# A change to a kernel

A Trainium2 kernel in raw Bass. Each change is traced through the code before it is run; then its result is given, and at the end why.

## The inputs

The reference program's inputs, by name, type and shape:

~~~text
x: float32 [4, 1024, 256]
ctx_1024: float32 [4, 154, 256]
fside_BxSxS2_0: float32 [4, 1024, 154]
L0_attn_cons_vec: float32 [16]
L0_attn_Wq: float32 [256, 256]
L0_attn_bq: float32 [256]
L0_attn_Wk: float32 [256, 256]
L0_attn_bk: float32 [256]
L0_attn_Wv: float32 [256, 256]
L0_attn_bv: float32 [256]
L0_attn_cg_W: float32 [256, 16]
L0_attn_cg_b: float32 [16]
L0_attn_am_W: float32 [16, 16]
L0_attn_am_b: float32 [16]
L0_attn_ca_Win: float32 [256, 768]
L0_attn_ca_bin: float32 [768]
L0_attn_ca_Wout: float32 [256, 256]
L0_attn_ca_bout: float32 [256]
L0_attn_mc_Win: float32 [256, 768]
L0_attn_mc_bin: float32 [768]
L0_attn_mc_Wout: float32 [256, 256]
L0_attn_mc_bout: float32 [256]
L0_attn_Wo: float32 [256, 256]
L0_attn_bo: float32 [256]
L0_xattn_Wq: float32 [256, 256]
L0_xattn_bq: float32 [256]
L0_xattn_Wk: float32 [256, 256]
L0_xattn_bk: float32 [256]
L0_xattn_Wv: float32 [256, 256]
L0_xattn_bv: float32 [256]
L0_xattn_Wo: float32 [256, 256]
L0_xattn_bo: float32 [256]
L0_xattn_distance_scaling: float32 []
L0_ffn_gate_w: float32 [256, 8]
L0_ffn_w_gate: float32 [8, 256, 512]
L0_ffn_w_up: float32 [8, 256, 512]
L0_ffn_w_down: float32 [8, 512, 256]
L0_ffn_ws_gate: float32 [256, 512]
L0_ffn_ws_up: float32 [256, 512]
L0_ffn_ws_down: float32 [512, 256]
~~~

## The kernel

This version passes the check below. Parts that the changes do not touch are left out, as marked.

~~~python
from contextlib import ExitStack
import concourse.bass as bass
from concourse import mybir
F32 = mybir.dt.float32
FR = mybir.dt.float32r
U32 = mybir.dt.uint32
ALU = mybir.AluOpType
ACT = mybir.ActivationFunctionType
AX = mybir.AxisListType
P = 128
B = 4
S = 1024
H = 256
KH = H // P
TOK = B * S
CH = 512
NT = CH // P
CPB = S // CH
NCH = TOK // CH
NH = 16
HD = H // NH
GH = 4
NG = NH // GH
AH = 32
BH = 4
BHD = H // BH
KC = S // P
CAUSAL_W = 0.7
# ... lines 29 to 35 stand in the diff
FB = D // P
EPS = 1e-5
def mm3(pe, out, la, lb, ra, rb):
    steps = [(x, y) for k in range(len(la)) for x, y in ((la[k], ra[k]), (la[k], rb[k]), (lb[k], ra[k]))]
    for n, (x, y) in enumerate(steps):
        last = pe.matmul(out, x, y, start=(n == 0), stop=(n == len(steps) - 1))
    return last
def halves(t, *rest):
    return [t[(slice(None), k, *rest)] for k in range(KH)]
def column(v):
    return v.rearrange("(c p) -> p c", p=P)
def rows(v, n=P):
    return v.rearrange("(o n) -> o n", o=1).broadcast_to([n, v.shape[0]])
class Kit:
    def __init__(self, nc, stack, name):
        self.nc, self.stack, self.name = nc, stack, name
    def sb(self, name, shape, dt=F32):
        return self.stack.enter_context(self.nc.sbuf_tensor(f"{self.name}_{name}", shape, dt))
    def ps(self, name, shape, dt=F32):
        return self.stack.enter_context(self.nc.psum_tensor(f"{self.name}_{name}", shape, dt))
    def sem(self, name):
        return self.stack.enter_context(self.nc.semaphore(f"{self.name}_{name}"))
def identity_phase(nc, ident):
    with ExitStack() as stack:
        k = Kit(nc, stack, "id")
        ones = k.sem("ones")
        done = k.sem("done")
        block = stack.enter_context(nc.Block())
        @block.vector
        def _(dve):
            dve.memset(ident[:], 1.0).then_inc(ones, 1)
        @block.gpsimd
        def _(pool):
            pool.wait_ge(ones, 1)
            pool.affine_select(out=ident[:], in_=ident[:], compare_op=ALU.is_equal, fill=0.0, base=0,
                               pattern=[[-1, P]], channel_multiplier=1).then_inc(done, 1)
            pool.wait_ge(done, 1)
def input_projections(nc, A, scr, ident):
    with ExitStack() as stack:
        k = Kit(nc, stack, "in")
        Q0, K0, G0, CQ, CK, V0, CV = (n * H for n in range(7))
        NW = 7 * H
        raw, wa, wb = k.sb("raw", [P, KH, NW]), k.sb("wa", [P, KH, NW], FR), k.sb("wb", [P, KH, NW], FR)
        cg = k.sb("cg", [P, KH, NH])
        amr = k.sb("amr", [HD + 2, NH])
        am = k.sb("am", [HD + 2, H])
        cons = k.sb("cons", [HD + 2, 1])
        gbias = k.sb("gbias", [P, KH])
        bias = k.sb("bias", [P, 4, KH])
        vbias = k.sb("vbias", [P, 2 * H])
        xt = k.sb("xt", [P, NT, H])
        xa, xb = k.sb("xa", [P, CPB, KH, CH], FR), k.sb("xb", [P, CPB, KH, CH], FR)
        mod = k.sb("mod", [P, KH, CH])
        t = k.sb("t", [P, 4, CH])
        ab = k.sb("ab", [P, 4, 2, CH])
        v16 = k.sb("v16", [P, CPB, NT, NH, AH])
        v64 = k.sb("v64", [P, CPB, NT, H])
        psx = k.ps("psx", [P, KH, CH])
        pso = k.ps("pso", [P, 2, CH])
        psg = k.ps("psg", [P, KH])
        w_in, small_in, am_in, cons_in, x_in = (k.sem(n) for n in ("w_in", "small_in", "am_in", "cons_in", "x_in"))
        cg_done, wa_done, w_done, am_done, v_set, cons_set, g_ps, g_done = (
            k.sem(n) for n in ("cg_done", "wa_done", "w_done", "am_done", "v_set", "cons_set", "g_ps", "g_done"))
# ... lines 99 to 120 left out
        def _(sp):
# ... lines 122 to 142 left out
            with sp.Fori(0, B) as b:
                for hf in range(CPB):
# ... lines 145 to 155 left out
                    sp.dma_start(scr["cv"][bass.ds(b * S + hf * CH, CH)].rearrange("(t p) c -> p t c", p=P), v64[:, hf])\
# ... lines 157 to 175 left out
        def _(pe):
            pe.wait_ge(cons_in, 16)
            pe.wait_ge(am_done, 1)
            for j in range(KH):
                last = pe.matmul(psg[:, j:j + 1], am[:, j * P:(j + 1) * P], cons[:], start=True, stop=True)
            last.then_inc(g_ps, 1)
            def turn(i):
                pe.wait_ge(x_in, 16 * i + 16)
                pe.wait_ge(xb_done, i + 1)
                for kh in range(KH):
                    for tt in range(NT):
                        last = pe.transpose(psx[:, kh, tt * P:(tt + 1) * P], xt[:, tt, kh * P:(kh + 1) * P], ident[:])
                last.then_inc(xT_ps, 1)
            def chunk(i, hf, more):
                pe.wait_ge(xb_done, i + 2)
                la, lb = halves(xa[:, hf]), halves(xb[:, hf])
                for n in range(NB):
# ... lines 193 to 201 left out
                    if kinds[n] == "v":
                        tok = slice((n - NB + NT) * P, (n - NB + NT + 1) * P)
                        mm3(pe, pso[:, n % 2], [x[:, tok] for x in la], [x[:, tok] for x in lb],
                            halves(wa, slice(V0, V0 + 2 * H)), halves(wb, slice(V0, V0 + 2 * H))).then_inc(mm_done, 1)
                    else:
                        w = slice(wcol[n], wcol[n] + P)
# ... lines 208 to 246 left out
            for hf in range(CPB):
                chunk(NCH - CPB + hf, hf, 1 - hf)
        @block.vector
        def _(dve):
            dve.wait_ge(small_in, 16 * 7)
            dve.sem_inc(xb_done, 1)
            dve.sem_inc(ev_dve, 2)
            for kh in range(KH):
                dve.tensor_copy(raw[:, kh, G0:G0 + H].rearrange("p (h d) -> p h d", h=NH),
                                cg[:, kh].unsqueeze(2).broadcast_to([P, NH, HD])).then_inc(cg_done, 1)
            dve.wait_ge(am_in, 48)
            dve.tensor_copy(am[:].rearrange("p (h d) -> p h d", h=NH),
                            amr[:].unsqueeze(2).broadcast_to([HD + 2, NH, HD])).then_inc(am_done, 1)
            dve.wait_ge(w_in, 16 * 5)
            dve.wait_ge(cg_done, KH)
            dve.tensor_copy(wa[:], raw[:]).then_inc(wa_done, 1)
            dve.wait_ge(wa_done, 1)
            dve.tensor_tensor(wb[:], raw[:], wa[:].bitcast(F32), ALU.subtract).then_inc(w_done, 1)
            dve.wait_ge(g_ps, 1)
            dve.tensor_copy(gbias[:], psg[:]).then_inc(g_done, 1)
            dve.wait_ge(v_set, 2)
            def take(i, slot):
                dve.wait_ge(xa_done, i + 1)
                dve.tensor_tensor(xb[:, slot], psx[:], xa[:, slot].bitcast(F32), ALU.subtract).then_inc(xb_done, 1)
            take(0, 0)
            def chunk(b, hf, more):
                i = CPB * b + hf
                for n in range(NB):
                    if n == TURN and more:
                        take(i + 1, 1 - hf)
                    if kinds[n] == "mod":
                        continue
                    if kinds[n] == "q":
                        s, j = split.index(n), n // 2
                        dve.wait_ge(mm_done, NB * i + n + 1)
                        dve.wait_ge(ev_act, NA * i + nth[n - 1] + 1)
                        dve.wait_ge(b_done, NS * i + s + 1)
                        dve.scalar_tensor_tensor(out=t[:, s % 4], in0=pso[:, n % 2], scalar=bias[:, 0, j:j + 1],
                                                 in1=mod[:, j], op0=ALU.add, op1=ALU.mult).then_inc(ev_dve, 1)
                        dve.wait_ge(ev_dve, 2 + ND * i + nth[n] + 1)
                    if kinds[n] == "lin":
                        s = split.index(n)
                        dve.wait_ge(ev_act, NA * i + nth[n] + 1)
                    if kinds[n] != "v":
                        dve.wait_ge(part_out[s % 4], 16 * (NS // 4 * i + s // 4 + 1))
                        dve.tensor_copy(ab[:, s % 4, 0].bitcast(FR), t[:, s % 4]).then_inc(a_done, 1)
                        continue
                    tt = n - NB + NT
                    dve.wait_ge(mm_done, NB * i + n + 1)
                    if tt == 0:
                        dve.wait_ge(v_out[hf], VS * b + VS)
                    dve.tensor_tensor(v16[:, hf, tt, :, 0:HD], pso[:, n % 2, 0:H].rearrange("p (h d) -> p h d", h=NH),
                                      vbias[:, 0:H].rearrange("p (h d) -> p h d", h=NH), ALU.add)
                    dve.tensor_tensor(v64[:, hf, tt], pso[:, n % 2, H:2 * H], vbias[:, H:2 * H], ALU.add).then_inc(ev_dve, 1)
            with dve.Fori(0, B - 1) as b:
                for hf in range(CPB):
                    chunk(b, hf, True)
            for hf in range(CPB):
                chunk(B - 1, hf, hf == 0)
def attend_narrow(nc, scr, moved):
    with ExitStack() as stack:
        k = Kit(nc, stack, "an")
# ... lines 309 to 321 stand in the diff
        mneg, mturn = k.sb("mneg", [P, CPB, 32]), k.sb("mturn", [P, 32])
        mrows = k.sb("mrows", [P, CPB, 32], FR)
        pst = k.ps("pst", [P, 3, CH])
        psm = k.ps("psm", [P, 2, HALVES, CH])
        pacc = k.ps("pacc", [P, CH])
        filled, filled_first, mneg_set = k.sem("filled"), k.sem("filled_first"), k.sem("mneg_set")
        loaded = [k.sem(f"loaded{n}") for n in range(NG)]
        m_out, mrow_in = moved
        ev_out = [k.sem(f"ev_out{h}") for h in range(CPB)]
        mx_ready, mx_done, m_chain, m_ready, row_moved = (
            k.sem(n) for n in ("mx_ready", "mx_done", "m_chain", "m_ready", "row_moved"))
# ... lines 333 to 338 stand in the diff
        NM = len(mx_list)
        PER = NM // NSTEP
        bank = [n % 3 if n < NST - 1 else 1 for n in range(NST)]
# ... lines 342 to 347 stand in the diff
        @block.sync
        def _(sp):
            def load(G, slot, first):
# ... lines 351 to 363 stand in the diff
                    .then_inc(loaded[slot], 16)
            def store(G, qh):
                sp.wait_ge(acc_out, CPB * G + qh + 2)
                sp.dma_start(scr["craw"][bass.ds(G * P, P), qh * CH:(qh + 1) * CH], ev[:, qh]).then_inc(ev_out[qh], 16)
            def group(b, g, more, first):
                G = b * NG + g
                if more:
                    load(G + 2, (g + 2) % NG, first)
                for qh in range(CPB):
                    store(G, qh)
            for qh in range(CPB):
                sp.sem_inc(ev_out[qh], 16)
            load(0, 0, True)
            load(1, 1, True)
            for g in range(NG):
                group(0, g, True, g < 2)
            with sp.Fori(1, B - 1) as b:
                for g in range(NG):
                    group(b, g, True, False)
            for g in range(NG):
                group(B - 1, g, g < 2, False)
            for qh in range(CPB):
# ... lines 386 to 394 stand in the diff
                turned = scr["m"][hq].rearrange("(c b r) -> b c r", b=4, r=32)
                for q in range(4):
                    pool.dma_start(turned[q], mrows[32 * q:32 * q + GH * NT, hq].bitcast(F32)).then_inc(m_out[hq], 16)
                pool.wait_ge(m_out[hq], 64 * G + 64)
                pool.sem_inc(row_seen, 1)
                for h in range(HALVES):
                    row = h * HROW + DATA
                    pool.dma_start(qs[row:row + 1, slot, :, hq * CH:(hq + 1) * CH].bitcast(F32),
                                   scr["m"][hq:hq + 1].rearrange("o (j n) -> o j n", j=GH)).then_inc(mrow_in[slot][hq], 16)
                pool.wait_ge(mrow_in[slot][hq], 32 * uses + 32)
                pool.sem_inc(row_moved, 1)
            with pool.Fori(0, B) as b:
                for g in range(NG):
                    for hq in range(CPB):
                        max_row(b * NG + g, g, b, hq)
        @block.tensor
        def _(pe):
# ... lines 412 to 432 stand in the diff
                if kc == 0:
                    pe.wait_ge(acc_out, CPB * G + qh + 1)
                for j in range(GH):
                    last = pe.matmul(pacc[j * AH:(j + 1) * AH], vs[:, slot, kc, j * AH:(j + 1) * AH],
                                     probs[:, s % TURNS, j], start=(kc == 0), stop=(kc == KC - 1))
                last.then_inc(pv_done, 1)
            def step(b, g, s, before, more):
                G = b * NG + g
                qh, kc = divmod(s, KC)
                if kc == 0:
                    pe.wait_ge(mrow_in[g][qh], 32 * b + 32)
                ahead, n0 = units_of(s)
                late = before is not None and before[2] % KC == 0
                for j in range(GH):
                    scores(G, g, s, j)
                    if j == 1 and before is not None and not late:
                        values(*before)
                    if j % 2 == 0:
                        if ahead == 0:
                            unit(G, g, b, n0 + j // 2)
                        elif more:
                            unit(G + 1, (g + 1) % NG, b + (g + 1) // NG, n0 + j // 2)
                if late:
                    values(*before)
            def rest(b, g, more):
                G = b * NG + g
                for s in range(LAG, NSTEP):
                    step(b, g, s, (G, g, s - LAG), more)
            def border(b, g, more):
# ... lines 462 to 468 stand in the diff
                step(0, 0, s, None, True)
            with pe.Fori(0, B - 1) as b:
                for g in range(NG):
                    rest(b, g, True)
                    border(b, g, True)
            for g in range(NG):
                rest(B - 1, g, g < NG - 1)
                if g < NG - 1:
                    border(B - 1, g, g + 1 < NG - 1)
            for s in range(NSTEP - LAG, NSTEP):
                values(B * NG - 1, NG - 1, s)
        @block.scalar
        def _(act):
            def step(G, s):
                for j in range(GH):
                    act.wait_ge(st_ready, GH * (NSTEP * G + s) + j + 1)
                    if j == 0:
                        act.wait_ge(pv_done, PV0 + NSTEP * G + s - TURNS + 1)
                    act.activation(probs[:, s % TURNS, j], pst[:, bank[GH * s + j]], ACT.Exp,
                                   scale=HD ** -0.5).then_inc(exp_done, 1)
            def copy_out(G, qh):
                act.wait_ge(pv_done, PV0 + NSTEP * G + KC * (qh + 1))
                act.wait_ge(ev_out[qh], 16 * G + 16)
                act.activation(ev[:, qh], pacc[:], ACT.Copy).then_inc(acc_out, 1)
            def rest(G):
                for s in range(LAG, NSTEP):
                    step(G, s)
                    if s == KC - 1 + LAG:
                        copy_out(G, 0)
            def border(G):
                for s in range(LAG):
                    step(G + 1, s)
            act.sem_inc(exp_done, EXP0)
            act.sem_inc(acc_out, 1)
            for s in range(LAG):
                step(0, s)
            with act.Fori(0, B - 1) as b:
                for g in range(NG):
                    G = b * NG + g
                    rest(G)
                    border(G)
                    copy_out(G, 1)
            for g in range(NG):
                G = (B - 1) * NG + g
                rest(G)
                if g < NG - 1:
                    border(G)
                copy_out(G, 1)
        @block.vector
        def _(dve):
            def unit(G, n):
                hq, j, i = mx_list[n]
                dve.wait_ge(mx_ready, NM * G + n + 1)
                col = j * NT + i
                dve.tensor_reduce(mneg[:, hq, col:col + 1], psm[:, n % 2], AX.XY, ALU.max, negate=True).then_inc(mx_done, 1)
            def finish(G, hq, first):
                dve.wait_ge(mx_done, 2 + NM * G + (hq + 1) * NM // CPB)
                dve.transpose(mturn[:], mneg[:, hq]).then_inc(m_chain, 1)
                dve.wait_ge(m_chain, CPB * G + hq + 1)
                if not first:
                    dve.wait_ge(row_moved, CPB * (G - 1) + hq + 1)
                dve.tensor_copy(mrows[:, hq], mturn[:]).then_inc(m_ready, 1)
            def units(G, s, more, first):
                ahead, n0 = units_of(s)
                if ahead and not more:
                    return
                for n in range(n0, n0 + PER):
                    unit(G + ahead, n)
                    if n % (NM // CPB) == NM // CPB - 1:
                        finish(G + ahead, mx_list[n][0], first and not ahead)
            def group(b, g, more, first):
                for s in range(NSTEP):
# ... lines 541 to 548 stand in the diff
                if n % (NM // CPB) == NM // CPB - 1:
                    finish(0, mx_list[n][0], True)
            for g in range(NG):
                group(0, g, True, g == 0)
            with dve.Fori(1, B - 1) as b:
                for g in range(NG):
                    group(b, g, True, False)
            for g in range(NG):
                group(B - 1, g, g < NG - 1, False)
def attend_wide(nc, src, name):
    with ExitStack() as stack:
        k = Kit(nc, stack, name)
        HP = 2
        NP = BH // HP
        NSTEP = CPB * KC
        MROW = P - 1
        RING = 4
        ADD0 = RING
        ONES = 32
        PV0 = NSTEP * (NP - 1) + RING
        MAX_LOADS, LOADS = 4, 3
        qs, ks = k.sb("qs", [P, NP, 2, HP, S], FR), k.sb("ks", [P, NP, 2, HP, S], FR)
        vs = k.sb("vs", [P, NP, KC, HP * BHD])
        ones = k.sb("ones", [P, ONES])
        probs = k.sb("probs", [P, RING, HP, CH])
        sums = k.sb("sums", [P, CPB, HP, CH])
        ev, evd = k.sb("ev", [P, CPB, CH]), k.sb("evd", [HP * ONES, CPB, CH])
        m1 = k.sb("m1", [P, CPB, HP * NT])
        mneg, mturn = k.sb("mneg", [P, 32]), k.sb("mturn", [P, 32])
        mrows = k.sb("mrows", [P, CPB, 32], FR)
        pst = k.ps("pst", [P, HP, CH])
        psm = k.ps("psm", [P, 2, 2, CH])
        pacc = k.ps("pacc", [P, CH])
        pden = k.ps("pden", [P, CH])
        filled_q, filled_k, mneg_set = k.sem("filled_q"), k.sem("filled_k"), k.sem("mneg_set")
        loaded_max = [k.sem(f"loaded_max{n}") for n in range(NP)]
        loaded = [k.sem(f"loaded{n}") for n in range(NP)]
        mrow_in = [[k.sem(f"mrow_in{n}{h}") for h in range(CPB)] for n in range(NP)]
        m_out = [k.sem(f"m_out{h}") for h in range(CPB)]
        ev_out = [k.sem(f"ev_out{h}") for h in range(CPB)]
        ones_set = k.sem("ones_set")
        mx_ready, mx_done, m_chain, m_ready, row_moved = (
            k.sem(n) for n in ("mx_ready", "mx_done", "m_chain", "m_ready", "row_moved"))
        st_ready, exp_done, pv_done, acc_out, den_ready, den_out = (
            k.sem(n) for n in ("st_ready", "exp_done", "pv_done", "acc_out", "den_ready", "den_out"))
        sum_done = [k.sem(f"sum_done{j}") for j in range(HP)]
        mx_list = [(hq, j, i) for hq in range(CPB) for j in range(HP) for i in range(NT)]
        NM = len(mx_list)
        HALF = NM // CPB
        FROM = 6
        upto = [0 if s < FROM else 2 * -(-(s - FROM + 1) * NM // (NSTEP - FROM)) for s in range(NSTEP)]
        block = stack.enter_context(nc.Block())
        def adds_before(G, s):
            x = s - RING
            x += x % KC == 0
            return ADD0 + (KC - 1) * (CPB * G + x // KC) + x % KC
        @block.sync
        def _(sp):
            def load(G, slot):
                sp.wait_ge(pv_done, PV0 + NSTEP * (G - NP + 1))
                for dst, src_, n, r, part in ((qs, "q", 0, 0, 0), (ks, "k", 0, 0, 0), (qs, "q", 0, 1, 0), (ks, "k", 0, 1, 1),
                                              (qs, "q", 1, 0, 1), (ks, "k", 1, 0, 0)):
# ... lines 611 to 613 left out
            def load_v(b, slot):
                sp.dma_start(vs[:, slot], src["v"][bass.ds(b * S, S), slot * P:(slot + 1) * P]
                             .rearrange("(c p) n -> p c n", p=P)).then_inc(loaded[slot], 16)
            def max_row(G, slot, uses, hq):
# ... lines 618 to 622 left out
                sp.dma_start(qs[MROW:P, slot, 1, :, hq * CH:(hq + 1) * CH].bitcast(F32),
# ... lines 624 to 658 left out
        def add_up(eng, j, G, s):
# ... lines 660 to 662 left out
            eng.wait_ge(exp_done, 2 + HP * (NSTEP * G + s) + j + 1)
            adds = (KC - 1) * (CPB * G + qh)
            if kc == 1:
                eng.wait_ge(den_ready, CPB * G + qh + 1)
                before = probs[:, (s - 1) % RING, j]
            else:
                eng.wait_ge(sum_done[j], ADD0 + adds + kc - 1)
                before = sums[:, qh, j]
            eng.tensor_tensor(sums[:, qh, j], before, probs[:, s % RING, j], ALU.add).then_inc(sum_done[j], 1)
        @block.gpsimd
        def _(pool):
            for slot in range(NP):
                pool.memset(qs[BHD:P, slot, 1].bitcast(F32), 0.0).then_inc(filled_q, 1)
# ... lines 676 to 682 left out
        def _(pe):
            def maxima(G, slot, uses, lo, hi):
                for u in range(lo, hi):
# ... lines 686 to 693 left out
                    q0 = (hq * NT + i) * P
                    last = pe.matmul(psm[:, n % 2, kh], qs[:, slot, 0, j, q0:q0 + P], ks[:, slot, 0, j, kh * CH:(kh + 1) * CH],
                                     start=True, stop=True)
                    if kh == 1:
                        last.then_inc(mx_ready, 1)
            def values(G, slot, s):
# ... lines 700 to 703 left out
                for j in range(HP):
                    last = pe.matmul(pacc[j * BHD:(j + 1) * BHD], vs[:, slot, kc, j * BHD:(j + 1) * BHD], probs[:, s % RING, j],
                                     start=(kc == 0), stop=(kc == KC - 1))
                last.then_inc(pv_done, 1)
            def row_sums(G, qh):
# ... lines 709 to 711 left out
                for j in range(HP):
                    last = pe.matmul(pden[j * ONES:(j + 1) * ONES], ones[:], sums[:, qh, j], start=True, stop=True)
                last.then_inc(den_ready, 1)
            def group(b, g, more):
# ... lines 716 to 718 left out
                for s in range(NSTEP):
# ... lines 720 to 723 left out
                    for j in range(HP):
                        pe.wait_ge(exp_done, HP * (NSTEP * G + s) + j + 1)
                        for n in range(2):
                            last = pe.matmul(pst[:, j], ks[:, g, n, j, kc * P:(kc + 1) * P],
                                             qs[:, g, n, j, qh * CH:(qh + 1) * CH], start=(n == 0), stop=(n == 1))
                        last.then_inc(st_ready, 1)
# ... lines 730 to 748 left out
        def _(act):
# ... lines 750 to 755 left out
            with act.Fori(0, B) as b:
                for g in range(NP):
                    G = b * NP + g
                    for s in range(NSTEP):
                        qh, kc = divmod(s, KC)
                        for j in range(HP):
                            act.wait_ge(st_ready, HP * (NSTEP * G + s) + j + 1)
# ... lines 763 to 765 left out
                            act.activation(probs[:, s % RING, j], pst[:, j], ACT.Exp, scale=BHD ** -0.5).then_inc(exp_done, 1)
# ... lines 767 to 770 left out
        def _(dve):
            def maxima(G, lo, hi):
                for n in range(lo // 2, hi // 2):
# ... lines 774 to 776 left out
                    dve.tensor_reduce(m1[:, hq, col:col + 1], psm[:, n % 2], AX.XY, ALU.max).then_inc(mx_done, 1)
# ... lines 778 to 806 left out
            for slot in range(NP):
                dve.memset(ks[BHD:P, slot, 1].bitcast(F32), 1.0).then_inc(filled_k, 1)
# ... lines 809 to 824 left out
def join_attention(nc, A, scr):
    with ExitStack() as stack:
# ... lines 827 to 829 left out
        wa, wb = k.sb("wa", [P, KH, 4 * H], FR), k.sb("wb", [P, KH, 4 * H], FR)
# ... lines 831 to 834 left out
        self32, sel = k.sb("self32", [32, 4, P]), k.sb("sel", [P, 4, P], FR)
        NSELF, NWIDE = B * NH * S // P, B * BH * S // P
        den, rden = k.sb("den", [P, NSELF + NWIDE]), k.sb("rden", [P, NSELF + NWIDE])
        recip = k.sb("recip", [P, 2, NSELF + NWIDE])
        rsplit = k.sb("rsplit", [P, 2, CH], FR)
        r16, c64 = k.sb("r16", [P, 2, KH, CH]), k.sb("c64", [P, 2, KH, CH])
        rn, cn = k.sb("rn", [P, 2, KH, CH]), k.sb("cn", [P, 2, KH, CH])
        cna, cnb = k.sb("cna", [P, 2, KH, CH], FR), k.sb("cnb", [P, 2, KH, CH], FR)
        rb = k.sb("rb", [P, 2, KH, CH])
        comb = k.sb("comb", [P, 2, KH, CH])
        coa, cob = k.sb("coa", [P, 2, KH, CH], FR), k.sb("cob", [P, 2, KH, CH], FR)
# ... lines 846 to 868 left out
        def _(sp):
# ... lines 870 to 883 left out
            def load(b, hf):
                sp.wait_ge(pb_done, NSP * b + NSP)
                cols = slice(hf * CH, (hf + 1) * CH)
# ... lines 887 to 900 left out
            def store_projected(b, hf):
# ... lines 902 to 908 left out
                sp.dma_start(scr["mv"][bass.ds(b * S + hf * CH, CH)].rearrange("(t p) c -> p t c", p=P), v64[:, hf])\
# ... lines 910 to 969 left out
        def _(pe):
# ... lines 971 to 977 left out
            def join(b, hf):
                pe.wait_ge(cnb_done, KH * (2 * b + hf) + KH)
                for c in range(KH):
                    w = slice(W0 + c * P, W0 + (c + 1) * P)
                    mm3(pe, pw[:, hf, c], halves(wa, w), halves(wb, w), [cna[:, hf, x] for x in range(KH)],
                        [cnb[:, hf, x] for x in range(KH)]).then_inc(pw_ready, 1)
            def project(b, hf):
# ... lines 985 to 987 left out
                for n in range(4 + NT):
# ... lines 989 to 992 left out
                    if n < 4:
                        w = slice(Q0 + n * P, Q0 + (n + 1) * P)
                        mm3(pe, po[:, n % 2], halves(wa, w), halves(wb, w), xa, xb).then_inc(po_ready, 1)
                    else:
                        tok = slice((n - 4) * P, (n - 3) * P)
                        mm3(pe, po[:, n % 2, 0:H], [x[:, tok] for x in xa], [x[:, tok] for x in xb],
                            halves(wa, slice(V0, V0 + H)), halves(wb, slice(V0, V0 + H))).then_inc(po_ready, 1)
# ... lines 1000 to 1049 left out
        def _(dve):
# ... lines 1051 to 1056 left out
            dve.tensor_copy(recip[:, 0].bitcast(FR), rden[:]).then_inc(recip_split, 1)
# ... lines 1058 to 1070 left out
            def spread_sums(b):
                for hf in range(CPB):
                    dve.wait_ge(raw_in[hf], 16 * RAWS * (b + 1))
                for m, (hf, n) in enumerate(spread):
                    if m == NSP // 2:
                        for x in range(2 * KH):
                            dve.wait_ge(cna_done, 2 * KH * b + x + 1)
                            at = (slice(None), x // KH, x % KH)
                            dve.tensor_tensor(cnb[at], cn[at], cna[at].bitcast(F32), ALU.subtract).then_inc(cnb_done, 1)
# ... lines 1080 to 1093 left out
            def project(b, hf):
                i = 2 * b + hf
                for s in range(4):
                    dve.wait_ge(t_done, 4 * i + s + 1)
                    dve.wait_ge(part_out[s], 16 * i + 16)
                    dve.tensor_copy(ab[:, s, 0].bitcast(FR), t[:, s]).then_inc(a_done, 1)
# ... lines 1100 to 1116 left out
def project_and_norm(nc, A, scr, ident, cross, keep=None):
    with ExitStack() as stack:
# ... lines 1119 to 1123 left out
        wa, wb = k.sb("wa", [P, KH, NW], FR), k.sb("wb", [P, KH, NW], FR)
# ... lines 1125 to 1127 left out
        self32, sel = k.sb("self32", [32, KH, P]), k.sb("sel", [P, KH, P], FR)
        NDEN = B * NR * S // P
        den, rden, recip = k.sb("den", [P, NDEN]), k.sb("rden", [P, NDEN]), k.sb("recip", [P, 2, NDEN])
        rsplit = k.sb("rsplit", [P, 2, CH], FR)
# ... lines 1132 to 1134 left out
        cna, cnb = k.sb("cna", [P, 2, KH, CH], FR), k.sb("cnb", [P, 2, KH, CH], FR)
# ... lines 1136 to 1139 left out
        if not cross:
            comb = k.sb("comb", [P, 2, KH, CH])
            z = k.sb("z", [P, 2, KH, CH])
            za, zb = k.sb("za", [P, 2, KH, CH], FR), k.sb("zb", [P, 2, KH, CH], FR)
            xa, xb = k.sb("xa", [P, 2, KH, CH], FR), k.sb("xb", [P, 2, KH, CH], FR)
# ... lines 1145 to 1165 left out
        def _(sp):
# ... lines 1167 to 1183 left out
            def load(b, hf):
                sp.wait_ge(pb_done, 4 * b + 4)
                cols = slice(hf * CH, (hf + 1) * CH)
# ... lines 1187 to 1202 left out
            def load_residual(b, hf):
                sp.wait_ge(x1_done, NT * (2 * b + hf) + NT)
                sp.dma_start(xt[:, hf], residual[bass.ds(b * S + hf * CH, CH)].rearrange("(t p) h -> p t h", p=P))\
                    .then_inc(res_in[hf], 16)
            def batch(b, ahead):
# ... lines 1208 to 1214 left out
                for hf in range(CPB):
                    if not cross:
                        sp.wait_ge(x1_done, 8 + NT * (2 * b + hf) + NT)
                        sp.dma_start(scr["x1"][bass.ds(b * S + hf * CH, CH)].rearrange("(t p) h -> p t h", p=P), x1[:, hf])\
# ... lines 1219 to 1288 left out
        def _(pe):
# ... lines 1290 to 1298 left out
            def mix(b, hf):
# ... lines 1300 to 1302 left out
                for c in range(KH):
                    w = slice(W0 + c * P, W0 + (c + 1) * P)
                    mm3(pe, pw[:, c], halves(wa, w), halves(wb, w), [cna[:, hf, x] for x in range(KH)],
                        [cnb[:, hf, x] for x in range(KH)]).then_inc(pw_ready, 1)
            def normalise(b, hf):
# ... lines 1308 to 1315 left out
                for tt in range(NT):
                    pe.wait_ge(y_done, NT * i + tt + 1)
                    tok = slice(tt * P, (tt + 1) * P)
                    mm3(pe, po[:, tt % 2, 0:H], [x[:, tok] for x in la], [x[:, tok] for x in lb],
                        halves(wa, slice(Y0, Y0 + H)), halves(wb, slice(Y0, Y0 + H))).then_inc(y_ready, 1)
            def turn(b, hf):
# ... lines 1322 to 1325 left out
                for kh in range(KH):
                    for tt in range(NT):
                        last = pe.transpose(turned[hf][:, kh, tt * P:(tt + 1) * P], x1[:, hf, tt, kh * P:(kh + 1) * P], ident[:])
                last.then_inc(xT_ready, 1)
            def queries(b, hf):
                i = 2 * b + hf
                pe.wait_ge(xb_done, i + 2)
                for n in range(KH):
                    pe.wait_ge(t_done, KH * i + n + 1)
                    w = slice(Q0 + n * P, Q0 + (n + 1) * P)
# ... lines 1336 to 1358 left out
        def _(act):
# ... lines 1360 to 1383 left out
            def turn(b, hf):
                act.wait_ge(xT_ready, 2 * b + hf + 1)
                dst = keep[0][:, :, bass.ds(b * S + hf * CH, CH)] if cross else xa[:, hf]
# ... lines 1387 to 1415 left out
        def _(dve):
# ... lines 1417 to 1426 left out
            dve.tensor_copy(recip[:, 0].bitcast(FR), rden[:]).then_inc(recip_split, 1)
# ... lines 1428 to 1484 left out
            def turn(b, hf):
                dve.wait_ge(xa_done, 2 * b + hf + 1)
                if cross:
                    tok = bass.ds(b * S + hf * CH, CH)
# ... lines 1489 to 1494 left out
            def queries(b, hf):
                i = 2 * b + hf
                for s in range(KH):
                    dve.wait_ge(t_done, 2 + KH * i + s + 1)
                    dve.wait_ge(part_out[hf][s], 16 * b + 16)
                    dve.tensor_copy(ab[:, hf, s, 0].bitcast(FR), t[:, hf, s]).then_inc(a_done, 1)
# ... lines 1501 to 1522 left out
def context_projections(nc, A, scr, ident, dist, distT):
    with ExitStack() as stack:
        k = Kit(nc, stack, "cx")
        NE_ = 2 * B
        HB = NE_ // 2
        raw = k.sb("raw", [P, KH, 2 * H])
        wa, wb = k.sb("wa", [P, KH, 2 * H], FR), k.sb("wb", [P, KH, 2 * H], FR)
# ... lines 1530 to 1532 left out
        xa, xb = k.sb("xa", [P, KH, NE_, EP], FR), k.sb("xb", [P, KH, NE_, EP], FR)
        t, ab = k.sb("t", [P, 4, HB, EP]), k.sb("ab", [P, 4, 2, HB, EP])
        v16 = k.sb("v16", [EP, NE_, NH, AH])
# ... lines 1536 to 1582 left out
        def _(pe):
            pe.wait_ge(ctx_in, 16)
            for n, (kh, u) in enumerate(x_units):
                if n >= 2:
                    pe.wait_ge(xb_done, n - 1)
                for e in range(HB):
                    last = pe.transpose(px[:, n % 2, e, 0:E2], ctx[:, HB * u + e, kh * P:(kh + 1) * P], ident[0:E2, 0:E2])
                last.then_inc(px_ready, 1)
            pe.wait_ge(xb_done, len(x_units))
            pe.wait_ge(w_done, 1)
            for n, (j, u) in enumerate(k_units):
                if n >= 2:
                    pe.wait_ge(t_done, n - 1)
                w, blocks = slice(j * P, (j + 1) * P), slice(HB * u, HB * u + HB)
                mm3(pe, po[:, n % 2, 0:HB * EP].rearrange("p (e n) -> p e n", n=EP), halves(wa, w), halves(wb, w),
                    halves(xa, blocks), halves(xb, blocks)).then_inc(k_ready, 1)
            for n in range(NE_):
# ... lines 1600 to 1603 left out
                w = slice(H, 2 * H)
                mm3(pe, po[0:EP, n % 2, 0:H], halves(xa, n), halves(xb, n), halves(wa, w), halves(wb, w)).then_inc(v_ready, 1)
            for n, (b, e, hq) in enumerate(d_units):
# ... lines 1607 to 1609 left out
                for i in range(NT):
                    last = pe.transpose(pd[0:E2, n % 2, i], dist[:, b, hq * NT + i, e * E2:(e + 1) * E2], ident[:])
                last.then_inc(pd_ready, 1)
        @block.scalar
        def _(act):
# ... lines 1615 to 1623 left out
            for n, (j, u) in enumerate(k_units):
                act.wait_ge(k_ready, n + 1)
                act.activation(t[:, n, :, 0:E2], po[:, n % 2, 0:HB * EP].rearrange("p (e n) -> p e n", n=EP)[:, :, 0:E2],
# ... lines 1627 to 1633 left out
        def _(dve):
# ... lines 1635 to 1639 left out
            for n, (kh, u) in enumerate(x_units):
                dve.wait_ge(xa_done, n + 1)
                blocks = slice(HB * u, HB * u + HB)
# ... lines 1643 to 1652 left out
            for n in range(len(k_units)):
                dve.wait_ge(t_done, n + 1)
                dve.tensor_copy(ab[:, n, 0].bitcast(FR), t[:, n]).then_inc(a_done, 1)
# ... lines 1656 to 1666 left out
def attend_cross(nc, scr, dist, distT):
    with ExitStack() as stack:
        k = Kit(nc, stack, "ac")
        ONE, LAST = 4 * HD, 6 * HD
        MROW = LAST - 1
        NSTEP = CPB * 2
        qs, ks = k.sb("qs", [LAST, NG, GH, S], FR), k.sb("ks", [LAST, NG, GH, 2, EP], FR)
        vs = k.sb("vs", [EP, NG, 2, GH * AH])
        probs = k.sb("probs", [EP, 2, GH, CH])
        ev = k.sb("ev", [P, CPB, CH])
        bias = k.sb("bias", [P, S // P, S2])
        m1 = k.sb("m1", [P, CPB, GH * NT])
        mneg, mturn = k.sb("mneg", [P, 32]), k.sb("mturn", [P, 32])
        mrows = k.sb("mrows", [P, CPB, 32], FR)
        pst = k.ps("pst", [P, 2, 2, CH])
        psm = k.ps("psm", [P, 2, 2, 2, P])
# ... lines 1683 to 1691 left out
        st_ready, add_done, exp_done, pv_done, acc_out = (
            k.sem(n) for n in ("st_ready", "add_done", "exp_done", "pv_done", "acc_out"))
        LOADS = 9
        PV0 = NSTEP * (NG - 1) + 2
        mx_list = [(hq, jp, i) for hq in range(CPB) for jp in range(GH // 2) for i in range(NT)]
# ... lines 1697 to 1700 left out
        def _(sp):
            def load(G, slot):
                sp.wait_ge(pv_done, PV0 + NSTEP * (G - NG + 1))
                for r, (qp, kp) in enumerate(((0, 0), (0, 1), (1, 0), (1, 1))):
                    sp.dma_start(qs[r * HD:(r + 1) * HD, slot].bitcast(F32),
                                 scr["xq"][qp, bass.ds(G * GH * HD, GH * HD)].rearrange("(j d) n -> d j n", j=GH))\
                        .then_inc(loaded[slot], 16)
                    sp.dma_start(ks[r * HD:(r + 1) * HD, slot].rearrange("p j e n -> p j (e n)").bitcast(F32),
                                 scr["xk"][kp, bass.ds(G * GH * HD, GH * HD)].rearrange("(j d) n -> d j n", j=GH))\
                        .then_inc(loaded[slot], 16)
                sp.dma_start(vs[:, slot], scr["xv"][bass.ds(G * 2 * EP, 2 * EP)].rearrange("(e p) n -> p e n", p=EP))\
                    .then_inc(loaded[slot], 16)
            def max_row(G, slot, uses, hq):
                sp.wait_ge(m_ready, CPB * G + hq + 1)
                turned = scr["m"][hq].rearrange("(c b r) -> b c r", b=4, r=32)
                for q in range(4):
                    sp.dma_start(turned[q], mrows[32 * q:32 * q + GH * NT, hq].bitcast(F32)).then_inc(m_out[hq], 16)
                sp.wait_ge(m_out[hq], 64 * G + 64)
                sp.dma_start(qs[MROW:LAST, slot, :, hq * CH:(hq + 1) * CH].bitcast(F32),
                             scr["m"][hq:hq + 1].rearrange("o (j n) -> o j n", j=GH)).then_inc(mrow_in[slot][hq], 16)
# ... lines 1721 to 1749 left out
        def _(pool):
            for slot in range(NG):
                pool.memset(qs[ONE:LAST, slot].bitcast(F32), 0.0).then_inc(filled_q, 1)
        @block.tensor
        def _(pe):
            def maxima(G, slot, uses, lo, hi):
                for n in range(lo, hi):
# ... lines 1757 to 1761 left out
                    q0 = (hq * NT + i) * P
                    for jj in range(2):
                        j = 2 * jp + jj
                        last = pe.matmul(psm[:, n % 2, jj, :, 0:EP], qs[0:MROW, slot, j, q0:q0 + P],
                                         ks[0:MROW, slot, j], start=True, stop=True)
                    last.then_inc(mx_ready, 1)
            def values(G, slot, s):
# ... lines 1769 to 1772 left out
                for j in range(GH):
                    last = pe.matmul(pacc[j * AH:(j + 1) * AH, qh], vs[:, slot, e, j * AH:(j + 1) * AH],
                                     probs[:, s % 2, j], start=(e == 0), stop=(e == 1))
                last.then_inc(pv_done, 1)
            def group(b, g, more):
                G = b * NG + g
                nxt = (G + 1, (g + 1) % NG, b + (g + 1) // NG)
                for s in range(NSTEP):
# ... lines 1781 to 1783 left out
                    for hp in range(2):
                        pe.wait_ge(add_done, 2 * NSTEP * G + 2 * s + hp + 1)
                        for jj in range(2):
                            j = 2 * hp + jj
                            last = pe.matmul(pst[0:EP, hp, jj], ks[:, g, j, e], qs[:, g, j, qh * CH:(qh + 1) * CH],
                                             start=True, stop=True)
                        last.then_inc(st_ready, 1)
# ... lines 1791 to 1822 left out
        def _(dve):
# ... lines 1824 to 1826 left out
            def maxima(G, lo, hi):
                for n in range(lo, hi):
# ... lines 1829 to 1831 left out
                    for jj in range(2):
                        col = (2 * jp + jj) * NT + i
                        scores = psm[:, n % 2, jj, :, 0:E2]
# ... lines 1835 to 1839 left out
            def finish(G, hq):
                dve.wait_ge(mx_done, 4 + 2 * (NM * G + (hq + 1) * NM // CPB))
                dve.tensor_scalar(mneg[:, 0:GH * NT], m1[:, hq], -1.0, None, ALU.mult).then_inc(m_chain, 1)
# ... lines 1843 to 1848 left out
            def group(b, g, more):
# ... lines 1850 to 1853 left out
                for s in range(NSTEP):
                    qh, e = divmod(s, 2)
                    for hp in range(2):
                        dve.wait_ge(st_ready, 2 * NSTEP * G + 2 * s + hp + 1)
                        if hp == 0:
                            dve.wait_ge(pv_done, PV0 + NSTEP * G + s - 1)
                        cols = slice(qh * CH, (qh + 1) * CH)
                        added = distT[:, b, e, cols] if isinstance(b, int) else \
                            distT[:, bass.ds(b, 1), e, cols].rearrange("p o n -> p (o n)")
                        dve.tensor_tensor(probs[:, s % 2, 2 * hp:2 * hp + 2], pst[0:EP, hp],
                                          added.unsqueeze(1).broadcast_to([EP, 2, CH]), ALU.add).then_inc(add_done, 1)
# ... lines 1865 to 1868 left out
            dve.memset(ks[ONE:LAST].bitcast(F32), 0.0).then_inc(zeroed, 1)
# ... lines 1870 to 1872 left out
            dve.memset(ks[ONE:LAST, :, :, :, 0:E2].bitcast(F32), 1.0).then_inc(filled_k, 1)
# ... lines 1874 to 1883 left out
def load_weights(sp, raw, gate, up, down, loaded):
    for src, at, n in ((gate, G0, KH * D), (up, U0, KH * D), (down, D0, FB * H)):
        sp.dma_start(raw[:, at:at + n].rearrange("p (k n) -> p k n", n=src.shape[-1]),
# ... lines 1887 to 1890 left out
def route(nc, A, ident, xa, xb, weight, expert_weights):
    with ExitStack() as stack:
        k = Kit(nc, stack, "ro")
        TT = TOK // P
        raw, wa, wb = k.sb("raw", [P, KH, NE]), k.sb("wa", [P, KH, NE], FR), k.sb("wb", [P, KH, NE], FR)
# ... lines 1896 to 1927 left out
        def _(pe):
            def turn(c):
# ... lines 1930 to 1932 left out
                for tt in range(NT):
                    last = pe.transpose(pt[:, c % 2, tt], lt[:, c % 2, tt * P:(tt + 1) * P], ident[0:NE, 0:NE])
                last.then_inc(t_ready, 1)
            pe.wait_ge(w_done, 1)
            for c in range(NCH):
                if c >= 2:
                    pe.wait_ge(l_done, c - 1)
                tok = slice(c * CH, (c + 1) * CH)
# ... lines 1941 to 1996 left out
def run_experts(nc, A, xa, xb, acc, weight, expert_weights, out):
    with ExitStack() as stack:
# ... lines 1999 to 2006 left out
        ha, hb = k.sb("ha", [P, FB, CH], FR), k.sb("hb", [P, FB, CH], FR)
        pg, pu, py = k.ps("pg", [P, 2, CH]), k.ps("pu", [P, 2, CH]), k.ps("py", [P, NT, CH])
# ... lines 2009 to 2052 left out
        def _(pe):
            def expert(e, slot):
                with pe.Fori(0, NCH) as c:
# ... lines 2056 to 2064 left out
                    for f in range(FB):
                        pe.wait_ge(b_done, 2 + FB * t + f + 1)
                        for tt in range(NT):
                            cols = slice(tt * P, (tt + 1) * P)
                            da, db = matrix(wa, slot, D0, f, H), matrix(wb, slot, D0, f, H)
                            for n, (x, y) in enumerate(((ha, da), (ha, db), (hb, da))):
                                last = pe.matmul(py[:, tt, 0:H], x[:, f, cols], y, start=(f == 0 and n == 0),
                                                 stop=(f == FB - 1 and n == 2))
                            if f == FB - 1:
                                last.then_inc(y_ready, 1)
# ... lines 2075 to 2158 left out
def decoder_layer(nc, A, out):
    scr = {name: nc.dram_tensor("scr_" + name, shape, F32, kind="Internal").ap() for name, shape in dict(
        q=[2, B * H, S], k=[2, B * H, S], v=[B * NG * S, GH * AH], m=[CPB, GH * CH], craw=[B * NH * AH, S],
        cq=[2, B * H, S], ck=[2, B * H, S], cv=[TOK, H], cm=[CPB, 2 * CH], cout=[B * H, S], cden=[B * BH, S],
        mq=[2, B * H, S], mk=[2, B * H, S], mv=[TOK, H], mm=[CPB, 2 * CH], mout=[B * H, S], mden=[B * BH, S],
        rself=[2, B * NH, S], rwide=[2, B * BH, S], comb=[B * H, S], x1=[TOK, H], xq=[2, B * H, S], xk=[2, B * H, 2 * EP], xv=[B * NG * 2 * EP, GH * AH],
        xm=[CPB, GH * CH], xcraw=[B * NH * AH, S]).items()}
    def named(**names):
        return {key: scr[name] for key, name in names.items()}
    with ExitStack() as stack:
# ... lines 2169 to 2180 left out
        with ExitStack() as inner:
            k = Kit(nc, inner, "bias")
            dist, distT = k.sb("dist", [P, B, S // P, S2]), k.sb("distT", [EP, B, 2, S])
# ... lines 2184 to 2186 left out
        xa, xb = k.sb("a", [P, KH, TOK], FR), k.sb("b", [P, KH, TOK], FR)
# ... lines 2188 to 2192 left out
        expert_weights = k.sb("raw", [P, 2, EW]), k.sb("a", [P, 2, EW], FR), k.sb("b", [P, 2, EW], FR)
# ... lines 2194 to 2200 left out
def kernel(**inputs):
# ... lines 2202 to 2215 left out
    out = nc.dram_tensor("out_0_dram", (B, S, H), F32, kind="ExternalOutput").ap()
# ... lines 2217 to 2219 left out
~~~

## The check

Each version is built for the chip and then run in the instruction-level simulator with its race detector on. The run must end, and the outputs must be finite and agree with the reference within bounds. A version can fail by a data race, a semaphore race, a deadlock, NaN or inf, wrong values, a read of memory that it has not written, or a refusal by the build. The simulator fills memory that was never written with NaN and refuses most reads of bytes that still belong to an earlier tile.

## Change 1, to the kernel above

~~~diff
--- before.py
+++ after.py
@@ -29,7 +29,7 @@
 META_W = (0.9 - 0.8) / 0.2 * 0.3
 S2 = 154
 E2 = S2 // 2
-EP = 96
+EP = 128
 LOWEST = -3e38
 NE = 8
 D = 512
@@ -309,13 +309,12 @@
         HALVES = 2
         HROW = P // HALVES
         DATA = 3 * HD
-        KROWS = DATA + 1
         NSTEP = CPB * KC
         LAG = 2
         TURNS = 4
         NST = GH * NSTEP
         LEAD = 14
-        qs, ks = k.sb("qs", [P, NG, GH, S], FR), k.sb("ks", [P, NG, GH, S // HALVES], FR)
+        qs, ks = k.sb("qs", [P, NG, GH, S], FR), k.sb("ks", [P, NG, GH, HALVES, S // HALVES], FR)
         vs = k.sb("vs", [P, NG, KC, GH * AH])
         probs = k.sb("probs", [P, TURNS, GH, CH])
         ev = k.sb("ev", [P, CPB, CH])
@@ -333,6 +332,8 @@
         row_seen = k.sem("row_seen")
         st_ready, exp_done, pv_done, acc_out = (k.sem(n) for n in ("st_ready", "exp_done", "pv_done", "acc_out"))
         LOADS = 13
+        FILLS = 6
+        QFILLS, KFILLS = 2, 4
         PV0 = NSTEP * (NG - 1) + TURNS
         EXP0 = 4
         mx_list = [(hq, j, i) for hq in range(CPB) for j in range(GH) for i in range(NT)]
@@ -342,6 +343,15 @@
         block = stack.enter_context(nc.Block())
         def last_use(n):
             return next(m for m in range(n - 1, n - NST, -1) if bank[m % NST] == bank[n])
+        def fill_queries(eng, slot, done):
+            for h in range(HALVES):
+                eng.memset(qs[h * HROW + 32:(h + 1) * HROW, slot].bitcast(F32), 0.0).then_inc(done, 1)
+        def fill_tails(eng, slot, done):
+            for h in range(HALVES):
+                eng.memset(ks[h * HROW + 32:(h + 1) * HROW, slot, :, h].bitcast(F32), 1.0).then_inc(done, 1)
+        def fill_others(eng, slot, done):
+            for h in range(HALVES):
+                eng.memset(ks[h * HROW:(h + 1) * HROW, slot, :, 1 - h].bitcast(F32), 0.0).then_inc(done, 1)
         def units_of(s):
             first = PER * (s + LEAD)
             return (0, first) if first < NM else (1, first - NM)
@@ -351,13 +361,14 @@
                 sp.wait_ge(pv_done, PV0 + NSTEP * (G - NG + 1))
                 for r, (qp, kp) in enumerate(((0, 0), (0, 1), (1, 0))):
                     if first and r == 2:
-                        sp.wait_ge(*((filled, 2 * slot) if slot else (filled_first, 2)))
+                        sp.wait_ge(filled, QFILLS + FILLS * slot)
+                        sp.wait_ge(filled_first, KFILLS)
                     for h in range(HALVES):
                         at = slice(h * HROW + r * HD, h * HROW + (r + 1) * HD)
                         sp.dma_start(qs[at, slot].bitcast(F32),
                                      scr["q"][qp, bass.ds(G * GH * HD, GH * HD)].rearrange("(j d) n -> d j n", j=GH))\
                             .then_inc(loaded[slot], 16)
-                        sp.dma_start(ks[at, slot].bitcast(F32),
+                        sp.dma_start(ks[at, slot, :, h].bitcast(F32),
                                      scr["k"][kp, bass.ds(G * GH * HD, GH * HD), h * (S // HALVES):(h + 1) * (S // HALVES)]
                                      .rearrange("(j d) n -> d j n", j=GH)).then_inc(loaded[slot], 16)
                 sp.dma_start(vs[:, slot], scr["v"][bass.ds(G * S, S)].rearrange("(c p) n -> p c n", p=P))\
@@ -386,9 +397,13 @@
                 sp.wait_ge(ev_out[qh], 16 + 16 * B * NG)
         @block.gpsimd
         def _(pool):
-            for slot in range(1, NG):
-                for h in range(HALVES):
-                    pool.memset(ks[h * HROW + 32:(h + 1) * HROW, slot].bitcast(F32), 1.0).then_inc(filled, 1)
+            for slot in range(NG):
+                fill_queries(pool, slot, filled)
+                if slot:
+                    fill_tails(pool, slot, filled)
+                    pool.wait_ge(filled, QFILLS + FILLS * slot - 2)
+                    fill_others(pool, slot, filled)
+                    pool.wait_ge(filled, QFILLS + FILLS * slot)
             def max_row(G, slot, uses, hq):
                 pool.wait_ge(m_ready, CPB * G + hq + 1)
                 pool.sem_inc(row_seen, 1)
@@ -412,21 +427,21 @@
             def unit(G, slot, uses, n):
                 hq, j, i = mx_list[n]
                 if n == 0:
+                    pe.wait_ge(filled, QFILLS + FILLS * slot)
                     pe.wait_ge(loaded[slot], 16 * LOADS * uses + 16 * LOADS)
                 pe.wait_ge(mx_done, NM * G + n + 1)
                 q0 = (hq * NT + i) * P
                 for h in range(HALVES):
                     at = slice(h * HROW, h * HROW + DATA)
-                    last = pe.matmul(psm[:, n % 2, h], qs[at, slot, j, q0:q0 + P], ks[at, slot, j], start=True, stop=True)
+                    last = pe.matmul(psm[:, n % 2, h], qs[at, slot, j, q0:q0 + P], ks[at, slot, j, h], start=True, stop=True)
                 last.then_inc(mx_ready, 1)
             def scores(G, slot, s, j):
                 qh, kc = divmod(s, KC)
                 h, c = divmod(kc, KC // HALVES)
                 n = GH * s + j
                 pe.wait_ge(exp_done, EXP0 + NST * G + last_use(n) + 1)
-                at = slice(h * HROW, h * HROW + KROWS)
-                pe.matmul(pst[:, bank[n]], ks[at, slot, j, c * P:(c + 1) * P],
-                          qs[at, slot, j, qh * CH:(qh + 1) * CH], start=True, stop=True).then_inc(st_ready, 1)
+                pe.matmul(pst[:, bank[n]], ks[:, slot, j, h, c * P:(c + 1) * P],
+                          qs[:, slot, j, qh * CH:(qh + 1) * CH], start=True, stop=True).then_inc(st_ready, 1)
             def values(G, slot, s):
                 qh, kc = divmod(s, KC)
                 pe.wait_ge(exp_done, EXP0 + NST * G + GH * (s + 1))
@@ -462,7 +477,7 @@
                 for s in range(LAG):
                     step(b + (g + 1) // NG, (g + 1) % NG, s, (b * NG + g, g, NSTEP - LAG + s), more)
             pe.sem_inc(pv_done, PV0)
-            pe.wait_ge(filled_first, 2)
+            pe.wait_ge(filled_first, KFILLS)
             for n in range(PER * LEAD):
                 unit(0, 0, 0, n)
             for s in range(LAG):
@@ -541,8 +556,8 @@
                     units(b * NG + g, s, more, first)
             dve.sem_inc(mx_done, 2)
             dve.memset(mneg[:], 0.0).then_inc(mneg_set, 1)
-            for h in range(HALVES):
-                dve.memset(ks[h * HROW + 32:(h + 1) * HROW, 0].bitcast(F32), 1.0).then_inc(filled_first, 1)
+            fill_tails(dve, 0, filled_first)
+            fill_others(dve, 0, filled_first)
             dve.wait_ge(mneg_set, 1)
             for n in range(PER * LEAD):
                 unit(0, n)
~~~

### Trace

1. Hunks in order:
 - `EP = 128`: widths and partition counts in `context_projections` and `attend_cross`, and the `xk`/`xv` scratch.
 - `KROWS` goes; `ks` becomes `[P, NG, GH, HALVES, 512]`.
 - `FILLS = 6`, `QFILLS = 2`, `KFILLS = 4` are added.
 - `fill_queries`, `fill_tails` and `fill_others` are defined: memsets on `qs` and `ks`.
 - `load`: two waits before `r == 2`, and a destination with index `h`.
 - Pool: fills for four slots, with two self-waits on `filled`.
 - PE: a `filled` wait in `unit`; `scores` contracts over all 128 partitions.
 - PE start: `filled_first` at 4.
 - DVE: fills for slot 0.

2. `EP`: are the shapes still within a bank? `po[:, n % 2, 0:HB * EP]` is 4·128 = 512 fp32, exactly 2 KiB, the limit the Trainium skill gives for one matmul output. In `attend_cross`, `psm` has a last dimension of `P`, so `0:EP` is the whole of it. One `n % 2` plane is 2·2·128·4 = 2048 bytes, one bank. `pst[0:EP, hp, jj]` uses 128 partitions and 512 columns. `pst` 4 banks, `psm` 2 and `pacc` (two planes of CH) 2 make 8. The shapes fit.

3. `EP` padding: who writes columns 77..127 of the keys, or rows 77..127 of `distT`? Evacuation into `t` covers only `0:E2`, and `ab` then copies all of `t[:, n]`. The pads existed at 96 too (77..95). Their initialisers in `context_projections` are left out, so whether they follow `EP` cannot be read here. In `attend_cross` the visible ones scale: `ks[ONE:LAST]` is zeroed whole, then `0:E2` is set to 1. The scratch is sized by `EP` and reloaded with `p=EP`. No printed line shows a fault.

4. SBUF in `attend_narrow`: `qs` 65536, `ks` 4·4·2·512·4 = 65536, `vs` 16384, `probs` 32768, `ev` 4096, `mneg`/`mturn`/`mrows` 640: 184960 bytes. The usable figure the Trainium skill gives is about 208 KiB, 212992. That leaves 28032 bytes for `ident` and whatever else is live. `dist` is allocated later in the printed order, in its own stack, and the call site of `attend_narrow` is left out. The local sum leaves ample room.

5. Fill counts on Pool. Slot 0: two query fills, `filled` = 2 = QFILLS. Slot 1: queries to 4, tails to 6; the wait is 2+6−2 = 6; others bring 8; the wait is 2+6 = 8. Slot 2: 10, 12, wait 12, then 14 and wait 14. Slot 3: 16, 18, wait 18, then 20 and wait 20. Every wait is reachable from Pool's own earlier work, so Pool cannot block itself. DVE gives `filled_first` 2 + 2 = 4 = KFILLS.

6. Can `filled >= 2` be met by another slot's increment first? Each Q7 core takes instructions in strict FIFO, and an instruction completes only when all eight cores have signalled. A later memset therefore cannot complete before an earlier one, and value 2 means both slot 0 query fills are done. The same holds for 8, 14 and 20. DVE alone raises `filled_first`, and its waits ask for the final total.

7. Do the fills overlap one another? `fill_tails` writes rows h·64+32..h·64+63 at half index `h`. `fill_others` writes rows h·64..h·64+63 at index `1 - h`. On one partition these are different 512-column runs, so DVE's back-to-back pair needs no wait. Starts are 32/96 with 32 rows and 0/64 with 64 rows, in SBUF, seen as fp32: ordinary memset operands.

8. Loads against fills. Rounds `r` = 0 and 1 go out before any wait on their slot's fills. They write `qs` rows 0..31 and 64..95, which `fill_queries` (32..63, 96..127) does not touch, and `ks` rows 0..31 of half h at index `h`, while `fill_others` touches those rows only at `1 - h`. Interleaved, but disjoint. Could a coarse detector object to interleaving? The passing code already writes `qs[row, slot, :, 512:1024]` for the second max row while `scores` for `qh` 0 read `0:512` of the same row, unordered; so exact regions are what counts.
 Round 2 writes rows 32..47 and 96..111, which the fills touch. `sp.wait_ge(filled, QFILLS + FILLS * slot)` and `sp.wait_ge(filled_first, KFILLS)` stand before it: 2 for slot 0, 8 for slot 1, then 14 and 20 from `group(0, 0)` and `group(0, 1)`, both with `first` true. At G = 4 `first` is false and slot 0 is long since filled. Closed by those waits.

9. Does a reload destroy the constants? Later loads write rows 0..47 and 64..111 at index `h`. The ones at rows 48..63/112..127 and the zeros at `1 - h` survive. In `qs`, row 48 and row 112 take the max row; rows 49..63 and 113..127 stay 0.

10. Values of `scores`, kc = 0 (h = 0): rows 0..47 give q·k in three split terms, row 48 gives 1·(−max), rows 49..63 give 1·0, rows 64..127 give 0·q. Middle, kc = 5: h = 1, c = 1; rows 64..111 carry data, row 112 the max, rows 0..63 meet zeros. Last, kc = 7: h = 1, c = 3, columns 384..511. The result equals the old 49-row product. Could 0·q be NaN? That needs every other-half `qs` row written: data rows by the 13 loads (3·2·2 + 1), the max row by both DMAs, since `mrow_in` is awaited at 32b+32 and each `h` adds 16, the tail by `fill_queries`. All are finite.

11. Are those writes ordered before PE reads? `unit` at n = 0 waits `filled` 2+6·slot and `loaded` 16·13·(uses+1), and that unit precedes its group's scores on the PE queue. Slot 0's `ks` constants come through `pe.wait_ge(filled_first, KFILLS)`. For a slot's max row, the Pool DMA waits `m_ready`, which follows PE maxima that followed the fill wait. So the row cannot be overwritten by zero.

12. WAR on reuse: `scores` now read the other half's rows too. The reload waits `pv_done` at PV0+16·(G−3). With PV0 = 52, G = 4 needs 68, which is 52 + 16 after group 0's last values. Those values wait on the exps of the same scores, so all row reads of slot 0 are over. The max-row DMA for the new group comes after maxima that came after the reload.

13. Deadlock: SP now waits for fills, and Pool reaches `max_row` only after all fills. Fills wait for nothing but themselves, DVE's fills come before its first `mx_ready` wait, and PE's added waits are only on those. No cycle forms.

14. PSUM and operands: `pst` 3 banks, `psm` 4 and `pacc` 1 are unchanged. `scores` uses a 128×128 stationary operand and 512 moving columns, both starting at partition 0. `unit` keeps 48 rows at 0 and 64, writing separate banks. `KROWS` had its only printed use in `scores`.

15. Forecast: a pass. The riskiest new access is the 128-row read in `scores`, which touches bytes formerly never read; `pe.wait_ge(filled, QFILLS + FILLS * slot)` with the `filled_first` wait closes it. What remains open is the unseen padding code under `EP = 128`, where unwritten pad bytes would show as NaN or an unwritten read.

Verdict before the run: it passes the check (chance of passing: 86 in 100).

### Result

The version passed the check. It also gave the right result on a Trainium2 chip.

## Why change 1 passed

A near version failed with a data race:

~~~text
RaceCondition: Serialization hazard (Pool instruction with Q7 core 0 writing SBUF partitions 32-47 then Pool instruction with Q7 core 2 writing SBUF partitions 32-47): the earlier instruction is Pool instruction #82 and engine Pool is only synchronized with Pool instructions through #77 when the current instruction issues; two Q7 cores both reading, or both writing, the same 16 SBUF partitions at the same time can corrupt data and hang the Pool engine (seen on trn2 hardware). Make the Pool engine wait for the earlier instruction's completion before it issues the current one.
Earlier instruction:
[cut]
~~~

From that version to this one:

~~~diff
--- before.py
+++ after.py
@@ -347,7 +347,8 @@
             for h in range(HALVES):
                 eng.memset(qs[h * HROW + 32:(h + 1) * HROW, slot].bitcast(F32), 0.0).then_inc(done, 1)
-        def fill_keys(eng, slot, done):
+        def fill_tails(eng, slot, done):
             for h in range(HALVES):
                 eng.memset(ks[h * HROW + 32:(h + 1) * HROW, slot, :, h].bitcast(F32), 1.0).then_inc(done, 1)
+        def fill_others(eng, slot, done):
             for h in range(HALVES):
                 eng.memset(ks[h * HROW:(h + 1) * HROW, slot, :, 1 - h].bitcast(F32), 0.0).then_inc(done, 1)
@@ -400,5 +401,8 @@
                 fill_queries(pool, slot, filled)
                 if slot:
-                    fill_keys(pool, slot, filled)
+                    fill_tails(pool, slot, filled)
+                    pool.wait_ge(filled, QFILLS + FILLS * slot - 2)
+                    fill_others(pool, slot, filled)
+                    pool.wait_ge(filled, QFILLS + FILLS * slot)
             def max_row(G, slot, uses, hq):
                 pool.wait_ge(m_ready, CPB * G + hq + 1)
@@ -553,5 +557,6 @@
             dve.sem_inc(mx_done, 2)
             dve.memset(mneg[:], 0.0).then_inc(mneg_set, 1)
-            fill_keys(dve, 0, filled_first)
+            fill_tails(dve, 0, filled_first)
+            fill_others(dve, 0, filled_first)
             dve.wait_ge(mneg_set, 1)
             for n in range(PER * LEAD):
~~~

The likeliest place to break is Pool's run of memsets. `fill_queries` and `fill_tails` start at partitions 32 and 96, while `fill_others` starts at 0 and 64 with 64 rows. Q7 cores are counted from the operand's start partition, so core 0 serves 32-47 in a memset starting at 32, and core 2 serves 32-47 in one starting at 0. That the bytes are disjoint does not help: the message's rule concerns two cores writing the same 16 partitions. The Trainium skill adds that consecutive Pool instructions are no barrier between cores.

The near version's `fill_keys` issued both loops with no wait between. Core 2 on 32-47 fits only the `fill_others` lines with h = 0; the earlier #82 is likely the tail memset at 32, possibly the query memset there, as the message does not name it.

Here `pool.wait_ge(filled, QFILLS + FILLS * slot - 2)` waits for 6, 12 and 18, which covers all queries and tails so far. The second wait, at 8 and 14, orders `fill_others` before the next slot's `fill_queries`; that reverse pair alone is not run. Queries and tails share starts, so the same core serves the same partitions. The chip run also gave the right result.

The trace in hindsight. The forecast was right, but the trace never reached this risk. Step 5 counted the Pool waits correctly, 6/8, 12/14 and 18/20, and asked only whether they could be reached. Step 7 asked whether the fills overlap and answered by columns; it did not ask which Q7 core serves which partitions, so it gave no reason for the two waits to exist. Step 15 named the 128-row read in `scores` as the riskiest access instead.

Step 3 left the padding initialisers open because they are left out; the run settles that they hold under `EP = 128`. Step 2's two planes for `pacc` rest on its use, not on a printed allocation. Step 8's inference that interleaved but disjoint regions are accepted agrees with the run.

To carry over. When a change adds consecutive Pool memsets with different start partitions, map each Q7 core from the start partition and check that a completion wait stands wherever two cores would write the same 16 partitions, even if the columns differ.
